# A change to a kernel

A Trainium2 kernel in raw Bass. Each change is traced through the code before it is run; then its result is given, and at the end why.

## The reference

~~~python
import numpy as np
import jax
import jax.numpy as jnp
def _softmax(x, axis=-1):
    return jax.nn.softmax(x, axis=axis)
def _gelu(x):
    return jax.nn.gelu(x, approximate=True)
def _silu(x):
    return jax.nn.silu(x)
def _sigmoid(x):
    return jax.nn.sigmoid(x)
def _layernorm(x, axis=-1, eps=1e-05):
    m = jnp.mean(x, axis=axis, keepdims=True)
    v = jnp.var(x, axis=axis, keepdims=True)
    return (x - m) / jnp.sqrt(v + eps)
def _scatter_add(tgt, idx, src, axis=0):
    return tgt.at[idx].add(src)
def _segment_sum(src, seg, n):
    return jax.ops.segment_sum(src, seg, n)
kernel_name = 'mk_adaln_d1_jaxref_r8_b6ec93'
def setup_inputs(seed: int=0):
    np.random.seed(seed)
    _w = jnp.asarray
    def _L0_attn_setup():
        import jax, jax.numpy as jnp
        import numpy as np
        EMB = 128
        NQ = 16
        NKV = 4
        D = 64
        B, S = (1, 256)
        ROPE_BASE = 10000.0
        def _rotary(t):
            d = t.shape[-1]
            inv_freq = 1.0 / ROPE_BASE ** (jnp.arange(0, d, 2, dtype=jnp.float32) / d)
            pos = jnp.arange(t.shape[1], dtype=jnp.float32)
            ang = pos[:, None] * inv_freq[None, :]
            cos = jnp.concatenate([jnp.cos(ang), jnp.cos(ang)], axis=-1)[None, :, None, :]
            sin = jnp.concatenate([jnp.sin(ang), jnp.sin(ang)], axis=-1)[None, :, None, :]
            x1, x2 = (t[..., :d // 2], t[..., d // 2:])
            t_rot = jnp.concatenate([-x2, x1], axis=-1)
            return t * cos + t_rot * sin
        key = jax.random.key(seed)
        ks = jax.random.split(key, 5)
        std = 0.02
        return {'x': jax.random.normal(ks[0], (B, S, EMB), jnp.float32), 'Wq': jax.random.normal(ks[1], (EMB, NQ * D), jnp.float32) * std, 'bq': jnp.zeros((NQ * D,), jnp.float32), 'Wk': jax.random.normal(ks[2], (EMB, NKV * D), jnp.float32) * std, 'bk': jnp.zeros((NKV * D,), jnp.float32), 'Wv': jax.random.normal(ks[3], (EMB, NKV * D), jnp.float32) * std, 'bv': jnp.zeros((NKV * D,), jnp.float32), 'Wo': jax.random.normal(ks[4], (NQ * D, EMB), jnp.float32) * std, 'bo': jnp.zeros((EMB,), jnp.float32)}
    _L0_attn_in = _L0_attn_setup()
    def _L0_ffn_setup():
        import jax, jax.numpy as jnp
        import numpy as np
        W_SCALE = 0.02
        TOP_K = 2
        key = jax.random.key(seed)
        ks = jax.random.split(key, 5)
        B, S, H, I, E = (2, 128, 128, 512, 8)
        return {'x': jax.random.normal(ks[0], (B, S, H), dtype=jnp.float32), 'gate': jax.random.normal(ks[1], (H, E), dtype=jnp.float32) * W_SCALE, 'experts_w1': jax.random.normal(ks[2], (E, H, I), dtype=jnp.float32) * W_SCALE, 'experts_w2': jax.random.normal(ks[3], (E, I, H), dtype=jnp.float32) * W_SCALE, 'experts_w3': jax.random.normal(ks[4], (E, H, I), dtype=jnp.float32) * W_SCALE}
    _L0_ffn_in = _L0_ffn_setup()
    _L0_c = _w((lambda *s: np.random.randn(*s).astype(np.float32) * 0.05)(1, 128))
    _L0_wmod = _w((lambda *s: np.random.randn(*s).astype(np.float32) * 0.05)(128, 6 * 128) * 128 ** (-0.5))
    _d = {'L0_attn_x': _L0_attn_in['x'], 'L0_attn_Wq': _L0_attn_in['Wq'], 'L0_attn_bq': _L0_attn_in['bq'], 'L0_attn_Wk': _L0_attn_in['Wk'], 'L0_attn_bk': _L0_attn_in['bk'], 'L0_attn_Wv': _L0_attn_in['Wv'], 'L0_attn_bv': _L0_attn_in['bv'], 'L0_attn_Wo': _L0_attn_in['Wo'], 'L0_attn_bo': _L0_attn_in['bo'], 'L0_ffn_gate': _L0_ffn_in['gate'], 'L0_ffn_experts_w1': _L0_ffn_in['experts_w1'], 'L0_ffn_experts_w2': _L0_ffn_in['experts_w2'], 'L0_ffn_experts_w3': _L0_ffn_in['experts_w3'], 'L0_c': _L0_c, 'L0_wmod': _L0_wmod}
    _x0 = _d['L0_attn_x']
    _d['L0_attn_x'] = jax.random.normal(jax.random.fold_in(jax.random.key(seed), 1), (1, 2048, 128), dtype=_x0.dtype)
    del _x0
    return _d
def reference(L0_attn_x, L0_attn_Wq, L0_attn_bq, L0_attn_Wk, L0_attn_bk, L0_attn_Wv, L0_attn_bv, L0_attn_Wo, L0_attn_bo, L0_ffn_gate, L0_ffn_experts_w1, L0_ffn_experts_w2, L0_ffn_experts_w3, L0_c, L0_wmod):
    def _L0_attn_ref(x, Wq, bq, Wk, bk, Wv, bv, Wo, bo):
        import jax, jax.numpy as jnp
        import numpy as np
        EMB = 128
        NQ = 16
        NKV = 4
        D = 64
        B, S = (1, 256)
        ROPE_BASE = 10000.0
        def _rotary(t):
            d = t.shape[-1]
            inv_freq = 1.0 / ROPE_BASE ** (jnp.arange(0, d, 2, dtype=jnp.float32) / d)
            pos = jnp.arange(t.shape[1], dtype=jnp.float32)
            ang = pos[:, None] * inv_freq[None, :]
            cos = jnp.concatenate([jnp.cos(ang), jnp.cos(ang)], axis=-1)[None, :, None, :]
            sin = jnp.concatenate([jnp.sin(ang), jnp.sin(ang)], axis=-1)[None, :, None, :]
            x1, x2 = (t[..., :d // 2], t[..., d // 2:])
            t_rot = jnp.concatenate([-x2, x1], axis=-1)
            return t * cos + t_rot * sin
        b, s, _ = x.shape
        g = NQ // NKV
        q = (x @ Wq + bq).reshape(b, s, NQ, D)
        k = (x @ Wk + bk).reshape(b, s, NKV, D)
        v = (x @ Wv + bv).reshape(b, s, NKV, D)
        q = _rotary(q)
        k = _rotary(k)
        qg = q.reshape(b, s, NKV, g, D)
        scale = 1.0 / jnp.sqrt(jnp.float32(D))
        logits = jnp.einsum('bqhgd,bkhd->bhgqk', qg, k) * scale
        causal = jnp.tril(jnp.ones((s, s), bool))
        logits = jnp.where(causal, logits, jnp.float32(-1e+30))
        w = jax.nn.softmax(logits, axis=-1)
        out = jnp.einsum('bhgqk,bkhd->bqhgd', w, v).reshape(b, s, NQ * D)
        return out @ Wo + bo
    def _L0_ffn_ref(x, gate, experts_w1, experts_w2, experts_w3):
        import jax, jax.numpy as jnp
        import numpy as np
        W_SCALE = 0.02
        TOP_K = 2
        E = experts_w1.shape[0]
        router_logits = jnp.einsum('bsh,he->bse', x, gate)
        routing_weights, selected = jax.lax.top_k(router_logits, TOP_K)
        routing_weights = jax.nn.softmax(routing_weights, axis=-1)
        onehot = jax.nn.one_hot(selected, E, dtype=x.dtype)
        tok_w = jnp.einsum('bsk,bske->bse', routing_weights, onehot)
        g = jnp.einsum('bsh,ehi->ebsi', x, experts_w1)
        u = jnp.einsum('bsh,ehi->ebsi', x, experts_w3)
        hid = jax.nn.silu(g) * u
        eo = jnp.einsum('ebsi,eih->ebsh', hid, experts_w2)
        out = jnp.einsum('ebsh,bse->bsh', eo, tok_w)
        return out
    x = L0_attn_x
    mod = (_silu(L0_c) @ L0_wmod).reshape(L0_c.shape[0], 6, 1, -1)
    sa, ca, ga, sb, cb, gb = (mod[:, 0], mod[:, 1], mod[:, 2], mod[:, 3], mod[:, 4], mod[:, 5])
    ga = (2 * (ga >= 0) - 1) * jnp.maximum(jnp.abs(ga), 0.25)
    gb = (2 * (gb >= 0) - 1) * jnp.maximum(jnp.abs(gb), 0.25)
    h = _layernorm(x, axis=-1) * (1 + ca) + sa
    x = x + ga * _L0_attn_ref(h, L0_attn_Wq, L0_attn_bq, L0_attn_Wk, L0_attn_bk, L0_attn_Wv, L0_attn_bv, L0_attn_Wo, L0_attn_bo)
    h = _layernorm(x, axis=-1) * (1 + cb) + sb
    x = x + gb * _L0_ffn_ref(h, L0_ffn_gate, L0_ffn_experts_w1, L0_ffn_experts_w2, L0_ffn_experts_w3)
    return x
_drawn_inputs = setup_inputs
def setup_inputs(seed=0):
    import zlib
    import numpy as np
    out = dict(_drawn_inputs(seed))
    spreads = {'L0_attn_bq': (0.0, 0.8),
     'L0_attn_bk': (0.0, 0.8),
     'L0_attn_bv': (0.0, 0.536),
     'L0_attn_bo': (0.0, 0.323)}
    factors = {'L0_attn_Wq': 8.0,
     'L0_attn_Wk': 8.0,
     'L0_attn_Wv': 8.0,
     'L0_attn_Wo': 3.813,
     'L0_ffn_gate': 8.0,
     'L0_ffn_experts_w1': 8.0,
     'L0_ffn_experts_w2': 8.0,
     'L0_ffn_experts_w3': 8.0}
    for name, (base, spread) in spreads.items():
        noise = np.random.default_rng([zlib.crc32(name.encode()), seed]).standard_normal(out[name].shape)
        drawn = base * np.exp(spread * noise) if base else spread * noise
        out[name] = jnp.asarray(drawn.astype(out[name].dtype))
    for name, factor in factors.items():
        out[name] = (out[name] * factor).astype(out[name].dtype)
    return out
~~~

## The kernel

This version passes the check below. Parts that the changes do not touch are left out, as marked.

~~~python
from contextlib import ExitStack
import numpy as np
import concourse.bass as bass
from concourse import mybir
ALU = mybir.AluOpType
ACT = mybir.ActivationFunctionType
AX = mybir.AxisListType
F32 = mybir.dt.float32
F32R = mybir.dt.float32r
BF16 = mybir.dt.bfloat16
P = 128
BANK = 512
HEAD = 64
HALF = HEAD // 2
# ... lines 15 to 17 left out
ROPE_BASE = 10000.0
def rotary_tables(tokens):
    inv_freq = (1.0 / np.float32(ROPE_BASE) ** (np.arange(0, HEAD, 2, dtype=np.float32) / np.float32(HEAD)))
# ... lines 21 to 32 stand in the diff
    }
def block_kernel(nc, x_in, Wq, bq, Wk, bk, Wv, bv, Wo, bo, gate, w1, w2, w3, c, wmod,
                 cos, sin, ident_in, causal_in, out):
    T, E = x_in.shape[1], x_in.shape[2]
    GROUPS = Wk.shape[1] // HEAD
    QH = Wq.shape[1] // HEAD // GROUPS
    PAIRS = QH // 2
    TILES = T // P
    QK = (QH + 1) * HEAD
    QKV = QK + HEAD
    NX, INNER = w1.shape[0], w1.shape[2]
    IT = INNER // P
    SLOT_TILES = 2 * TILES + NX
    SLOT_QUADS, Y_ROWS = 4, 8
    ROW = E + 4
    W_FIRST, W_STEP, FIRST, TOKEN = range(E, ROW)
    Y_SPACE = 3 * T + SLOT_TILES * P
# ... lines 50 to 55 stand in the diff
    assert E == P and SCALE == 0.125 and QH == 4
    PAIR_STEPS = range(CHUNKS * PAIRS)
    N_J = CHUNKS * PAIRS
# ... lines 59 to 107 left out
    before = np.cumsum([0.0] + [weight(x) for x in main])
# ... lines 109 to 112 left out
        before[k] = before[k - 1]
    def place(items, lo, hi):
        at = [begin[int(x)] + (x % 1) * (begin[int(x) + 1] - begin[int(x)]) for x in (lo, hi)]
# ... lines 116 to 141 left out
    last_pair = [
        place(diag_steps(5), 6.05, 6.1), place(tail_steps(5), 6.15, 6.5),
        place([("ln_stats", 0)], 6.54, 6.55), place([("ln_scale", 0)], 6.59, 6.6),
        place([("ln_turn", r) for r in range(CHUNKS - 1)], 6.66, 6.72),
        place([("router", 0)], 6.76, 6.78), place([("count", 0)], 6.9, 6.92),
        place([("send", t) for t in range(EARLY)], 6.95, 7.9), place([("weights", e) for e in range(EARLY_LOWS)], 7.2, 7.6),
        place(diag_steps(7), 8.01, 8.38), place(tail_steps(7)[:-1], 8.4, 9.0),
    ]
    def group_order(*more):
        return [y for items in ([(float(b), x) for b, x in zip(before, main) if x[0] != "gap"], [(begin[end], x) for x in pending],
# ... lines 152 to 158 stand in the diff
    for k in range(2 * TB + 2):
        i = TILES + k
# ... lines 161 to 166 stand in the diff
            maxima_first = maxima_first[n:]
    steps = of_group(lead_in, -1)
    placed = []
    for g in range(GROUPS):
        order = group_order(*(next_group if g < GROUPS - 1 else last_pair))
        at = [(p + g * begin[end], x) for (p, _), x in zip(order, of_group([x for _, x in order], g))]
# ... lines 173 to 211 left out
    with ExitStack() as ctx:
        def sb(name, shape, dt=F32):
            return ctx.enter_context(nc.sbuf_tensor(name, shape, dt))
        def sem(name):
            return ctx.enter_context(nc.semaphore(name))
        PS = ctx.enter_context(nc.psum_tensor("PS", [P, 8, BANK], F32))
        SCORES, RING, AV = 0, 2, 6
        ident = sb("ident", [P, P])
# ... lines 220 to 228 left out
        hT = in_lower(TILES, P)
        wqkv, bqkv = in_lower(GROUPS, QKV), in_lower(GROUPS, QKV)
        cos_sb, sin_sb = in_lower(TILES, HALF), in_lower(TILES, HEAD)
# ... lines 232 to 236 left out
        c_sb = sb("c_sb", [P, 1])
        ones = sb("ones", [P, HEAD])
        gate_sb = sb("gate_sb", [P, NX])
        modcol = sb("modcol", [P, 4])
        gates = sb("gates", [P, 2, E])
        XA = sb("XA", [P, TILES, E])
        stats = sb("stats", [P, TILES, 6])
        moments = sb("moments", [P, TILES, 2])
        rstd = sb("rstd", [P, TILES])
# ... lines 246 to 249 left out
        at = 0
# ... lines 251 to 268 left out
        inv_cols = sb("inv_cols", [P, BANK // 32])
# ... lines 270 to 273 left out
        X = full[:, 0].rearrange("p a b -> p (a b)").rearrange("p (i e) -> p i e", e=E)
        flat = full[:, :].rearrange("p q a b -> p (q a b)")
        normed = flat[:, 3 * TB * BANK:4 * TB * BANK].rearrange("p (i e) -> p i e", e=E)
        wmod_sb = full[:, 1].rearrange("p a b -> p (a b)")[:, 0:6 * E]
        causal = full[:, 2, 0, 0:2 * P].rearrange("p (a b) -> p a b", b=P)
# ... lines 279 to 296 left out
        rows_late = in_full(TB * ROW).rearrange("p (i e) -> p i e", e=ROW)
# ... lines 298 to 302 left out
        rows_early = lower[:, rows_early_at:rows_early_at + EARLY * ROW].rearrange("p (i e) -> p i e", e=ROW)
# ... lines 304 to 329 left out
        TABLES = [tables_of(lower[:, beats_at:hT_early_at]), tables_of(in_full(EARLY * NX * NX))]
# ... lines 331 to 336 left out
        mask16 = sb("mask16", [P, EARLY, NX], BF16)
        slot_of = sb("slot_of", [P, 2, TILES], mybir.dt.uint32)
        expert_of = sb("expert_of", [P, SLOT_TILES], mybir.dt.int32)
# ... lines 340 to 347 stand in the diff
        norm_transposed, hT_ready = sem("norm_transposed"), sem("hT_ready")
        q_scaled, masks_ready, modcol_ready = sem("q_scaled"), sem("masks_ready"), sem("modcol_ready")
        proj_added, pool_chain, rotated_ready, pool_added = (
            sem("proj_added"), sem("pool_chain"), sem("rotated_ready"), sem("pool_added"))
        ring_filled, ring_act, ring_dve, vector_chain = (
            sem("ring_filled"), sem("ring_act"), sem("ring_dve"), sem("vector_chain"))
        max_ready, scores_ready, probs_ready, pv_done = (
            sem("max_ready"), sem("scores_ready"), sem("probs_ready"), sem("pv_done"))
        diag_added, sum_ready, attn_ready = sem("diag_added"), sem("sum_ready"), sem("attn_ready")
        quad_added = sem("quad_added")
        pads_ready = sem("pads_ready")
        parts_ready, low_ready, q_max_ready = sem("parts_ready"), sem("low_ready"), sem("q_max_ready")
        router_filled, logits_ready, exp_logits = sem("router_filled"), sem("logits_ready"), sem("exp_logits")
        ld_w13 = [sem("ld_w13_%d" % e) for e in range(NX)]
        ld_w2 = sem("ld_w2")
        w_rounded, low_pool, low_dve = sem("w_rounded"), sem("low_pool"), sem("low_dve")
        out_added, late_filled, late_taken = sem("out_added"), sem("late_filled"), sem("late_taken")
        masks16_ready = sem("masks16_ready")
        numbered, blank_ready = sem("numbered"), sem("blank_ready")
        chosen, counted, slots_ready, owners_ready = (
            sem("chosen"), sem("counted"), sem("slots_ready"), sem("owners_ready"))
        cleared, scattered, fetched = sem("cleared"), sem("scattered"), [sem("fetched%d" % k) for k in range(SLOT_QUADS)]
        x_turned, x_scaled, x_rounded, x_split = sem("x_turned"), sem("x_scaled"), sem("x_rounded"), sem("x_split")
        gu_filled, silu_ready, hidden_ready = sem("gu_filled"), sem("silu_ready"), sem("hidden_ready")
        hidden_turned, hidden_copied = sem("hidden_turned"), sem("hidden_copied")
        y_filled, y_copied = sem("y_filled"), sem("y_copied")
        written = [sem("written%d" % k) for k in range(Y_ROWS)]
        back_ready, ld_y = sem("back_ready"), [sem("ld_y%d" % k) for k in range(CHUNKS)]
        y_added = sem("y_added")
# ... lines 377 to 382 stand in the diff
        TURN_BANK, LATE_BANK = AV, AV + 1
        assert LAST % 2 == 1
        POOL_LOWS, DVE_LOWS = range(EARLY_LOWS, NX - 2), range(NX - 2, NX)
        BATCH = [(range(EARLY), rows_early), (range(EARLY, TILES), rows_late)]
# ... lines 387 to 394 left out
        QUADS_OF_SLOTS = -(-SLOT_TILES // TB)
        def quad_tiles(n):
# ... lines 397 to 412 stand in the diff
            sp.wait_ge(q_max_ready, n.number["low"])
            def load_raw(e):
                for a, w in enumerate((w1, w3)):
                    sp.dma_start(raw[:, e, a, :], w[e]).then_inc(ld_w13[e], 16)
            for e in range(FIRST_RAW):
                load_raw(e)
            sp.wait_ge(slots_ready, 1)
            sp.wait_ge(owners_ready, 1)
            for e in range(FIRST_RAW, NEXT_RAW):
                load_raw(e)
            sp.wait_ge(scattered, 2 * EARLY * 16)
            for e in range(NEXT_RAW, NX):
                load_raw(e)
            sp.wait_ge(pv_done, n.number["pv"])
            sp.wait_ge(diag_added, n.number["diagsum"] // 2)
            sp.dma_start(w2_sb, w2.rearrange("x (t p) e -> p x t e", p=P)).then_inc(ld_w2, 16)
            def fetch(k):
                tiles = quad_tiles(k)
# ... lines 431 to 434 left out
            sp.wait_ge(ring_filled, n.slot_at["rowsum", LAST - 1] + 1)
            sp.wait_ge(pool_added, n.at["poolsum", LAST, 1, 1] + 1)
            for q in range(QUADS_OF_SLOTS):
                if q >= SLOT_QUADS:
                    sp.wait_ge(x_turned, q - SLOT_QUADS + 1)
                    sp.wait_ge(back_ready, q - SLOT_QUADS + 1)
                if q == EARLY_SLOTS // TB:
                    sp.wait_ge(scattered, 2 * TILES * 16)
                fetch(q)
            for k in range(Y_ROWS):
                sp.wait_ge(written[k], len(range(k, SLOT_TILES, Y_ROWS)) * 16)
# ... lines 446 to 450 left out
            for ch in range(CHUNKS):
                sp.wait_ge(y_added, ch + 1)
                sp.dma_start(out[0].rearrange("(i p) e -> p i e", p=P)[:, ch * TB:(ch + 1) * TB],
                             XA[:, ch * TB:(ch + 1) * TB]).then_inc(stored, 16)
            sp.wait_ge(stored, CHUNKS * 16)
        @block.gpsimd
        def _(pool):
# ... lines 458 to 462 left out
            nc.gpsimd.memset(k_split[:, :, 1, HEAD:HEAD + 1].bitcast(F32), 1.0)
            nc.gpsimd.memset(k_split[:, :, 1, HEAD + 1:P].bitcast(F32), 0.0)
            nc.gpsimd.memset(q_max[:, :, :, :, HEAD + 1:P].bitcast(F32), 0.0)
            for r in range(1, TB):
                nc.gpsimd.memset(diag[:, :, r, 0:r * P], 0.0)
            nc.gpsimd.memset(ones[:], 1.0).then_inc(pads_ready, 1)
            nc.gpsimd.iota(slot_of[:, 0, :].bitcast(mybir.dt.int32), [[P, TILES]], base=0, channel_multiplier=1)
            nc.gpsimd.iota(back_to[:].bitcast(mybir.dt.int32), [[P, SLOT_TILES]], base=2 * T, channel_multiplier=1)
            nc.gpsimd.iota(expert_of[:], [[1, SLOT_TILES]], base=0, channel_multiplier=0)
# ... lines 472 to 478 stand in the diff
                        rotary(x)
                    elif x[0] == "send":
                        send(x[1])
# ... lines 482 to 503 left out
                                                               diag[:, m, r + 1, r * P:BANK], ALU.add)
                        last.then_inc(pool_added, 1)
# ... lines 506 to 511 stand in the diff
                qk = qkv_sb[:, i % 2, :].rearrange("p (h n) -> p h n", n=HEAD)
                rc = rot_cos[:].rearrange("p (h n) -> p h n", n=HEAD)
                rs = rot_sin[:].rearrange("p (h n) -> p h n", n=HEAD)
                ro = rotated[:, i % 2].rearrange("p (h n) -> p h n", n=HEAD)
                halves = 2 * (QH + 1)
                link(nc.gpsimd.tensor_tensor(rot_cos[:].rearrange("p (h n) -> p h n", n=HALF),
                                             qkv_sb[:, i % 2, :].rearrange("p (h n) -> p h n", n=HALF),
                                             cos_sb[:, i:i + 1, :].broadcast_to([P, halves, HALF]), ALU.mult))
                for lo, hi in ((0, HALF), (HALF, HEAD)):
                    sn = sin_sb[:, i:i + 1, lo:hi].broadcast_to([P, QH + 1, HALF])
# ... lines 522 to 527 left out
            def send(t):
# ... lines 529 to 531 left out
                tiles, rows = BATCH[late]
                for choice in range(2):
                    nc.gpsimd.indirect_dma_start(sent.ap(), bass.IndirectOffsetOnAxis(ap=slot_of[:, choice, t:t + 1], axis=0),
                                                 rows[:, t - tiles[0], :], None).then_inc(scattered, 16)
# ... lines 536 to 540 left out
            def split_rows(q):
                width = len(quad_tiles(q)) * P
                pool.wait_ge(x_rounded, q + 1)
                nc.gpsimd.tensor_tensor(h_parts[:, q % 2, 1, 0:width], hT_full[:, q % 2, 0:width],
                                        h_parts[:, q % 2, 0, 0:width].bitcast(F32), ALU.subtract).then_inc(x_split, 1)
# ... lines 546 to 551 left out
            for k in range(SLOT_TILES):
                if k >= 2:
                    send_back(k - 2)
                if k == LATE_SEND:
                    for t in range(EARLY, TILES):
                        send(t)
                if quad_turn(k) is not None:
                    split_rows(quad_turn(k))
            send_back(SLOT_TILES - 2)
# ... lines 561 to 586 stand in the diff
                n_tiles = len(BATCH[batch][0])
                act.wait_ge(logits_ready, 1 + batch)
                nc.scalar.activation(tok_w[:, 0:n_tiles], logits[:, 0:n_tiles], ACT.Exp).then_inc(exp_logits, 1)
# ... lines 590 to 594 left out
            def ring_to(dst, key, width, shape=None):
# ... lines 596 to 630 left out
            def round_parts(x):
# ... lines 632 to 635 left out
                q = rotated[:, b % 2, 0:QH * HEAD].rearrange("p (h n) -> p h n", n=HEAD)
                k = rotated[:, b % 2, QH * HEAD:QK].unsqueeze(1).broadcast_to([P, 2, HEAD])
                nc.scalar.copy(q_split[:, b, :, 0, :], q)
                nc.scalar.copy(k_split[:, b, 0, :].rearrange("p (a n) -> p a n", a=2), k).then_inc(parts_ready, 1)
                nc.scalar.copy(q_max[:, ch % 2, b, :, 0:HEAD], q).then_inc(q_max_ready, 1)
            def walk():
# ... lines 642 to 647 stand in the diff
                        ring_to(QT[:, ch % 2, :, t * P:(t + 1) * P], ("q",) + x[1:], QH * P, QH)
                        ring_to(KT[:, :, key_at(x[1]):key_at(x[1]) + P], ("k",) + x[1:], 2 * P, 2)
                    elif x[0] == "qmax":
# ... lines 651 to 653 left out
                    elif x[0] == "ln_stats":
                        deviation(0)
                    elif x[0] == "ln_turn":
                        act.wait_ge(ring_filled, n.slot_at[x] + 1)
                        modulated(hT_early[:, x[1] * TB:(x[1] + 1) * TB, :], RING + n.slot_at[x] % RING_BANKS, 1)\
                            .then_inc(ring_act, 1)
                    elif x[0] == "router":
# ... lines 661 to 667 stand in the diff
            def turned_rows(q):
                width = len(quad_tiles(q)) * P
# ... lines 670 to 673 left out
                nc.scalar.activation(hT_full[:, q % 2, 0:width], PS[:, TURN_BANK, 0:width], ACT.Identity,
                                     bias=modcol[:, 2:3], scale=modcol[:, 3:4]).then_inc(x_scaled, 1)
                nc.scalar.activation(h_parts[:, q % 2, 0, 0:width], PS[:, TURN_BANK, 0:width], ACT.Identity,
# ... lines 677 to 683 left out
            for k in range(SLOT_TILES):
# ... lines 685 to 692 left out
                if k == LATE_TURN:
                    act.wait_ge(late_filled, 2)
                    modulated(hT_late, LATE_BANK, 1).then_inc(hT_ready, 1)
# ... lines 696 to 701 left out
        def _(dve):
# ... lines 703 to 707 left out
            def tile_stats(source, tiles):
                for i in tiles:
                    last = nc.vector.bn_stats(stats[:, i, :], source[:, i, :])
                link(last)
                for i in tiles:
                    last = nc.vector.bn_aggr(moments[:, i, :], stats[:, i, :])
                link(last)
            def variance(tiles):
                t = slice(tiles[0], tiles[-1] + 1)
                nc.vector.tensor_scalar(moments[:, t, 1], moments[:, t, 1], LN_EPS, None, ALU.add)\
                  .then_inc(var_ready, 1)
            def normalise(source, to, tiles, part):
                t = slice(tiles[0], tiles[-1] + 1)
                dve.wait_ge(std_ready, part)
                link(nc.vector.reciprocal(rstd[:, t], rstd[:, t]))
                for i in tiles:
                    last = nc.vector.tensor_scalar(to[:, i - tiles[0], 0:E], source[:, i, :], moments[:, i, 0:1],
                                                   rstd[:, i:i + 1], ALU.subtract, ALU.mult)
                    if i % TB == TB - 1:
# ... lines 727 to 732 stand in the diff
                    link(nc.vector.scalar_tensor_tensor(out=gate_abs[:], in0=gates[:], scalar=-1.0, in1=gates[:],
                                                        op0=ALU.mult, op1=ALU.max))
                    nc.vector.tensor_scalar(gate_abs[:], gate_abs[:], GATE_FLOOR, None, ALU.max)
                    link(nc.vector.tensor_scalar(gate_sign[:], ga_gb, 0.0, 2.0, ALU.is_ge, ALU.mult))
                    link(nc.vector.scalar_tensor_tensor(out=gates[:], in0=gate_sign[:], scalar=-1.0, in1=gate_abs[:],
                                                        op0=ALU.add, op1=ALU.mult))
                    nc.vector.memset(PS[:, AV + 1, :], 0.0)
                    link(nc.vector.tensor_tensor(gate_bo[:], gates[:, 0, :], bo_sb[:], ALU.mult))
                elif part == 1:
                    nc.vector.tensor_tensor(XA[:], X[:], gate_bo[:].unsqueeze(1).broadcast_to([P, TILES, E]), ALU.add)
                else:
                    for g in range(GROUPS):
# ... lines 745 to 763 stand in the diff
            vlinks = [0]
            def vlink(ins):
# ... lines 766 to 768 left out
            def step(x):
                def ring_wait(key):
# ... lines 771 to 777 stand in the diff
                    tile_stats(XA, range(EARLY))
                    variance(range(EARLY))
                    dve.wait_ge(pv_done, n.at["pv", LAST - N_J, CHUNKS - 1, TB - 1] + 1)
# ... lines 781 to 787 stand in the diff
                elif kind == "count":
                    weights(0)
                    bank = ring_wait(x)
                    early_places(PS[:, bank])
                elif kind == "weights":
                    weights_low(x[1])
                elif kind == "proj":
                    g, i = divmod(x[1], TILES)
# ... lines 796 to 803 left out
                elif kind == "low":
# ... lines 805 to 809 left out
                    nc.vector.tensor_tensor(k_split[:, b, 1, 0:HEAD], rotated[:, b % 2, QH * HEAD:QK],
                                            k_split[:, b, 0, 0:HEAD].bitcast(F32), ALU.subtract).then_inc(low_ready, 1)
                elif kind == "max":
# ... lines 813 to 815 left out
                    width = BANK if b < ch else (t + 1) * P
                    if ch == 0:
                        nc.vector.tensor_reduce(q_max[:, 0, t, 2 * (J % PAIRS) + m, HEAD:HEAD + 1],
                                                PS[:, bank, 0:width], AX.X, ALU.max, negate=True).then_inc(ring_dve, 1)
                    else:
                        nc.vector.reduce_max(part_max[:, t, b:b + 1], PS[:, bank, 0:width], AX.X).then_inc(ring_dve, 1)
# ... lines 822 to 889 left out
            dve.wait_ge(pads_ready, 1)
# ... lines 891 to 894 left out
            def tables():
# ... lines 896 to 901 left out
                nc.vector.tensor_scalar(ones16, causal16[:, 0, :], 0.0, 1.0, ALU.mult, ALU.add).then_inc(masks16_ready, 1)
# ... lines 903 to 922 left out
            def weights(batch):
                tiles, rows = BATCH[batch]
# ... lines 925 to 927 left out
                dve.wait_ge(exp_logits, 1 + batch)
# ... lines 929 to 940 left out
            def place_rows(batch, counts):
                tiles = BATCH[batch][0]
# ... lines 943 to 954 left out
                nc.vector.tensor_copy(slot_of[:, :, tiles[0]:tiles[-1] + 1], place_of[:, :, 0:nt]).then_inc(slots_ready, 1)
# ... lines 956 to 1002 left out
            def late_owners():
                tiles = range(EARLY_SLOTS, SLOT_TILES)
# ... lines 1005 to 1025 left out
            def addresses(q):
                dve.wait_ge(fetched[q % SLOT_QUADS], (q // SLOT_QUADS + 1) * 16)
                tiles = slice(quad_tiles(q)[0], quad_tiles(q)[-1] + 1)
# ... lines 1029 to 1033 left out
                nc.vector.scalar_tensor_tensor(out=back_to[:, tiles], in0=other[:, tiles], scalar=float(T), in1=tail[3],
                                               op0=ALU.mult, op1=ALU.add).then_inc(back_ready, 1)
            def y_out(k):
# ... lines 1037 to 1039 left out
                nc.vector.scalar_tensor_tensor(out=y_rows[:, k % Y_ROWS, :], in0=PS[:, y_bank(k), 0:E],
                                               scalar=weight_of[:, k:k + 1], in1=gates[:, 1, :],
                                               op0=ALU.mult, op1=ALU.mult).then_inc(y_copied, 1)
            def late(k):
                if k == LATE_OUT:
                    dve.wait_ge(late_filled, 1)
                    rows = XA[:, EARLY:TILES, :].rearrange("p a b -> p (a b)")
                    link(nc.vector.tensor_tensor(rows, rows, PS[:, LATE_BANK, :], ALU.add))
                    dve.sem_inc(late_taken, 1)
# ... lines 1049 to 1055 stand in the diff
                elif k == LATE_ROUTER + 1:
                    weights(1)
                elif k == LATE_COUNT:
# ... lines 1059 to 1080 left out
            for ch in range(CHUNKS):
                dve.wait_ge(ld_y[ch], 32)
                link(nc.vector.tensor_tensor(of_chunk(XA, ch), of_chunk(XA, ch), of_chunk(returned[:, 0], ch), ALU.add))
                nc.vector.tensor_tensor(of_chunk(XA, ch), of_chunk(XA, ch), of_chunk(returned[:, 1], ch), ALU.add)\
# ... lines 1085 to 1108 stand in the diff
                    known[id(s)] = value
                    pe.wait_ge(s, value)
            def step(x):
                def ring_bank(key):
                    k = n.slot_at[key]
                    if k >= RING_BANKS:
                        engine = n.engine_of[k - RING_BANKS]
                        need(ring_sem[engine], n.engine_of[:k - RING_BANKS + 1].count(engine))
                    return RING + k % RING_BANKS
                def taken(key):
                    if key in n.slot_at:
# ... lines 1120 to 1126 stand in the diff
                    i = x[1]
                    need(low_ready, n.at["low", i] + 1)
                    bank = ring_bank(("q", i))
                    for h in range(QH):
                        last = nc.tensor.transpose(PS[:, bank, h * P:(h + 1) * P],
                                                   q_split[:, i % TB, h].rearrange("p a b -> p (a b)").bitcast(F32),
                                                   ident[:])
                    last.then_inc(ring_filled, 1)
                    bank = ring_bank(("k", i))
                    for m in range(2):
                        last = nc.tensor.transpose(PS[:, bank, m * P:(m + 1) * P], k_split[:, i % TB, m].bitcast(F32),
                                                   ident[:])
# ... lines 1139 to 1144 stand in the diff
                    last_bank = b == ch
                    w = (t + 1) * P if last_bank else BANK
                    keys = key_at(J // N_J * TILES + b * TB)
# ... lines 1148 to 1153 left out
                elif kind == "qmax":
                    _, J, m = x
                    need(max_ready, n.at["maxed", J, m] + 1)
                    if ("low", J // PAIRS * TB + TB - 1) in n.at:
                        need(q_max_ready, n.at["low", J // PAIRS * TB + TB - 1] + 1)
                    bank = ring_bank(x)
                    for t in range(TB):
                        last = nc.tensor.transpose(PS[:, bank, t * P:(t + 1) * P],
                                                   q_max[:, J // PAIRS % 2, t, 2 * (J % PAIRS) + m, :].bitcast(F32),
                                                   ident[:])
                    last.then_inc(ring_filled, 1)
# ... lines 1165 to 1170 stand in the diff
                        need(probs_ready, k - SCORE_BANKS + 1)
                    keys = key_at(J // N_J * TILES + q * TB + r)
                    q0 = r * P if q == ch else 0
                    bank = SCORES + k % SCORE_BANKS
# ... lines 1175 to 1219 left out
                elif kind == "count":
                    need(masks16_ready, 1)
                    need(chosen, 1)
                    count(PS[:, ring_bank(x)], EARLY).then_inc(ring_filled, 1)
                elif kind == "out":
# ... lines 1225 to 1227 left out
                    for t in range(TB):
                        for j in range(PAIRS):
                            last = nc.tensor.matmul(PS[:, bank, t * P:(t + 1) * P], attnT[:, j, t * P:(t + 1) * P],
                                                    wo_sb[:, ch // CHUNKS, j, :],
                                                    start=(j == 0), stop=(j == PAIRS - 1))
                    last.then_inc(ring_filled, 1)
            def count(bank, nt):
# ... lines 1235 to 1237 left out
                for t in range(nt - 1):
                    last = nc.tensor.matmul(bank[:, (t + 1) * NX:nt * NX], ones16,
                                            mask16[:, t:t + 1, :].broadcast_to([P, nt - 1 - t, NX]),
# ... lines 1241 to 1247 stand in the diff
                pe.wait_ge(fetched[q % SLOT_QUADS], (q // SLOT_QUADS + 1) * 16)
                if q >= 1:
                    pe.wait_ge(x_rounded, q)
                for j, k in enumerate(quad_tiles(q)):
                    last = nc.tensor.transpose(PS[:, TURN_BANK, j * P:(j + 1) * P], slots[:, q % SLOT_QUADS * TB + j, 0:E], ident[:])
# ... lines 1253 to 1286 left out
            def late(k):
# ... lines 1288 to 1294 left out
                elif k == LATE_TURN:
                    pe.wait_ge(norm_ready, 2 * CHUNKS)
# ... lines 1297 to 1299 left out
                elif k == LATE_ROUTER:
                    pe.wait_ge(hT_ready, CHUNKS + 1)
# ... lines 1302 to 1315 left out
            pe.wait_ge(ring_act, n.engine_of.count("act"))
            pe.wait_ge(ring_dve, n.engine_of.count("dve"))
# ... lines 1318 to 1348 left out
    for i, (shape, dtype) in enumerate(_OUTS):
# ... lines 1350 to 1354 left out
~~~

## The check

Each version is built for the chip and then run in the instruction-level simulator with its race detector on. The run must end, and the outputs must be finite and agree with the reference within bounds. A version can fail by a data race, a semaphore race, a deadlock, NaN or inf, wrong values, a read of memory that it has not written, or a refusal by the build. The simulator fills memory that was never written with NaN and refuses most reads of bytes that still belong to an earlier tile.

## Change 1, to the kernel above

~~~diff
--- before.py
+++ after.py
@@ -21,12 +21,14 @@
     angle = np.arange(tokens, dtype=np.float32)[:, None] * inv_freq.astype(np.float32)[None, :]
     cos, sin = np.cos(angle).astype(np.float32), np.sin(angle).astype(np.float32)
     return cos, np.concatenate([-sin, sin], 1)
+def by_partition(table):
+    return np.ascontiguousarray(table.reshape(-1, P, table.shape[1]).transpose(1, 0, 2).reshape(P, -1))
 def constants(tokens):
     cos, sin = rotary_tables(tokens)
     row, col = np.arange(P)[:, None], np.arange(P)[None, :]
     return {
-        "k_cos": cos,
-        "k_sin": sin,
+        "k_cos": by_partition(cos),
+        "k_sin": by_partition(sin),
         "k_ident": np.eye(P, dtype=np.float32),
         "k_causal": np.stack([np.where(col <= row, 0.0, MASKED), np.where(row <= col, 0.0, MASKED)], 1)
         .astype(np.float32),
@@ -50,6 +52,7 @@
     TB = BANK // P
     SCORE_BANKS, RING_BANKS, KEY_SLOTS = 2, 4, 5
     CHUNKS = TILES // TB
+    LEAD = 2 * TB
     EARLY, EARLY_LOWS = TILES - TB, 3
     EARLY_SLOTS = (2 * EARLY * P - NX * (P - 1) + P - 1) // P // TB * TB
     SCALE = float(HEAD) ** -0.5
@@ -152,7 +155,7 @@
                                 *side, *more) for y in items]
     def of_group(order, g):
         per_group = {"proj": TILES, "low": TILES, "qk": TILES, "out": CHUNKS}
-        alone = ("modulation", "ln_stats", "ln_scale", "ln_turn", "router", "count", "send", "weights")
+        alone = ("modulation", "norm_x", "turn_x", "ln_stats", "ln_scale", "ln_turn", "router", "count", "send", "weights")
         return [x if x[0] in alone else (x[0], x[1] + g * per_group.get(x[0], N_J)) + x[2:] for x in order]
     lead_in = []
     maxima_first = max_steps(end) + [("qmax", end, 1)] + max_steps(end + 1) + [("qmax", end + 1, 1)]
@@ -161,6 +164,8 @@
         lead_in += [("proj", i)] * (k < 2 * TB) + [("low", i - 1)] * (0 < k <= 2 * TB) + [("qk", i - 2)] * (k > 1)
         if k % 2 and k // 2 in range(1, 4):
             lead_in.append(("modulation", k // 2 - 1))
+        if k == 2:
+            lead_in += [("norm_x", 0), ("turn_x", 2), ("turn_x", 3)]
         if k > TB + 1:
             n = len(maxima_first) // TB if k < 2 * TB + 1 else len(maxima_first)
             lead_in += maxima_first[:n]
@@ -340,8 +345,9 @@
         back_to = sb("back_to", [P, SLOT_TILES], mybir.dt.uint32)
         sent = nc.dram_tensor("sent", [SLOT_TILES * P, ROW], F32)
         made = nc.dram_tensor("made", [Y_SPACE, E], F32)
-        ld_x, ld_mod, ld_const, ld_attn = (
-            sem("ld_x"), sem("ld_mod"), sem("ld_const"), sem("ld_attn"))
+        ld_x, ld_c, ld_mod, ld_ident, ld_causal = (
+            [sem("ld_x0"), sem("ld_x1")], sem("ld_c"), sem("ld_mod"), sem("ld_ident"), sem("ld_causal"))
+        ld_const, ld_first, ld_attn = sem("ld_const"), sem("ld_first"), sem("ld_attn")
         dve_chain, silu_c_ready, mod_filled, mod_ready = (
             sem("dve_chain"), sem("silu_c_ready"), sem("mod_filled"), sem("mod_ready"))
         var_ready, std_ready, norm_ready = sem("var_ready"), sem("std_ready"), sem("norm_ready")
@@ -377,6 +383,7 @@
         stored = sem("stored")
         block = ctx.enter_context(nc.Block())
         POOL_OPS = 4
+        PROJECTIONS = ((Wq, bq, slice(0, QH * HEAD)), (Wk, bk, slice(QH * HEAD, QK)), (Wv, bv, slice(QK, QKV)))
         ring_sem = {"act": ring_act, "dve": ring_dve}
         n = Counts(steps)
         LAST = GROUPS * N_J - 1
@@ -397,16 +404,25 @@
             return range(n * TB, min((n + 1) * TB, SLOT_TILES))
         @block.sync
         def _(sp):
-            sp.dma_start(X[:], x_in[0].rearrange("(i p) e -> p i e", p=P)).then_inc(ld_x, 16)
+            def load_x(tiles, landed):
+                sp.dma_start(X[:, tiles], x_in[0].rearrange("(i p) e -> p i e", p=P)[:, tiles]).then_inc(landed, 16)
+            load_x(slice(0, LEAD), ld_x[0])
             sp.dma_start(wmod_sb[:], wmod).then_inc(ld_mod, 16)
-            sp.dma_start(c_sb[:], c.rearrange("a e -> e a")).then_inc(ld_mod, 16)
-            sp.dma_start(ident[:], ident_in).then_inc(ld_const, 16)
-            sp.dma_start(causal[:], causal_in).then_inc(ld_const, 16)
+            load_x(slice(LEAD, TILES), ld_x[1])
+            sp.dma_start(causal[:], causal_in).then_inc(ld_causal, 16)
             sp.dma_start(bo_sb[:], bo.partition_broadcast(P)).then_inc(ld_const, 16)
+            sp.dma_start(gate_sb[:], gate).then_inc(ld_const, 16)
             sp.dma_start(wo_sb[:], Wo.rearrange("(g j p) e -> p g j e", p=P, j=PAIRS))\
               .then_inc(ld_const, 16)
-            sp.dma_start(gate_sb[:], gate).then_inc(ld_const, 16)
+            for w, b, at in PROJECTIONS:
+                width = at.stop - at.start
+                sp.dma_start(wqkv[:, 1:GROUPS, at], w.rearrange("e (g n) -> e g n", g=GROUPS)[:, 1:GROUPS]).then_inc(ld_attn, 16)
+                sp.dma_start(bqkv[:, 1:GROUPS, at], b[width:GROUPS * width].rearrange("(g n) -> g n", n=width)
+                             .partition_broadcast(P)).then_inc(ld_attn, 16)
+            sp.dma_start(cos_sb[:, LEAD:TILES], cos.rearrange("p (i d) -> p i d", d=HALF)[:, LEAD:TILES]).then_inc(ld_attn, 16)
+            sp.dma_start(sin_sb[:, LEAD:TILES], sin.rearrange("p (i d) -> p i d", d=HEAD)[:, LEAD:TILES]).then_inc(ld_attn, 16)
             sp.wait_ge(blank_ready, 1)
+            sp.wait_ge(ld_attn, 128)
             sp.dma_start(sent.ap().rearrange("(k p) e -> p k e", p=P),
                          blank[:]).then_inc(cleared, 16)
             sp.wait_ge(low_ready, n.number["low"])
@@ -472,7 +488,7 @@
             nc.gpsimd.memset(blank[:, :, 0:TOKEN], 0.0).then_inc(numbered, 1)
             pool.wait_ge(numbered, 1)
             nc.gpsimd.tensor_copy(blank[:, :, TOKEN], back_to[:].bitcast(mybir.dt.int32)).then_inc(blank_ready, 1)
-            pool.wait_ge(ld_attn, 128)
+            pool.wait_ge(ld_first, 128)
             def walk():
                 for x in n.order:
                     if x[0] == "proj":
@@ -506,6 +522,8 @@
             def rotary(x):
                 i = x[1] % TILES
                 pool.wait_ge(proj_added, n.at[x] + 1)
+                if n.at[x] == LEAD:
+                    pool.wait_ge(ld_attn, 128)
                 if n.at[x] >= 2:
                     pool.wait_ge(low_ready, n.at[x] - 1)
                     pool.wait_ge(q_max_ready, n.at[x] - 1)
@@ -561,26 +579,36 @@
             send_back(SLOT_TILES - 1)
         @block.scalar
         def _(act):
-            for w, b, at in ((Wq, bq, slice(0, QH * HEAD)), (Wk, bk, slice(QH * HEAD, QK)), (Wv, bv, slice(QK, QKV))):
-                act.dma_start(wqkv[:, 0:GROUPS, at], w.rearrange("e (g n) -> e g n", g=GROUPS)).then_inc(ld_attn, 16)
-                act.dma_start(bqkv[:, 0:GROUPS, at], b.rearrange("(g n) -> g n", g=GROUPS).partition_broadcast(P))\
-                   .then_inc(ld_attn, 16)
-            act.dma_start(cos_sb[:], cos.rearrange("(i p) d -> p i d", p=P)).then_inc(ld_attn, 16)
-            act.dma_start(sin_sb[:], sin.rearrange("(i p) d -> p i d", p=P)).then_inc(ld_attn, 16)
-            act.wait_ge(ld_mod, 32)
+            act.dma_start(c_sb[:], c.rearrange("a e -> e a")).then_inc(ld_c, 16)
+            act.dma_start(ident[:], ident_in).then_inc(ld_ident, 16)
+            for w, b, at in PROJECTIONS:
+                width = at.stop - at.start
+                act.dma_start(wqkv[:, 0, at], w[:, 0:width]).then_inc(ld_first, 16)
+                act.dma_start(bqkv[:, 0, at], b[0:width].partition_broadcast(P)).then_inc(ld_first, 16)
+            act.dma_start(cos_sb[:, 0:LEAD], cos.rearrange("p (i d) -> p i d", d=HALF)[:, 0:LEAD]).then_inc(ld_first, 16)
+            act.dma_start(sin_sb[:, 0:LEAD], sin.rearrange("p (i d) -> p i d", d=HEAD)[:, 0:LEAD]).then_inc(ld_first, 16)
+            act.wait_ge(ld_c, 16)
             nc.scalar.activation(silu_c[:], c_sb[:, 0:1].broadcast_to([P, P]), ACT.Silu).then_inc(silu_c_ready, 1)
-            act.wait_ge(var_ready, 1)
-            nc.scalar.activation(rstd[:], moments[:, :, 1], ACT.Sqrt).then_inc(std_ready, 1)
+            act.wait_ge(pads_ready, 1)
+            nc.scalar.activation(inv_cols[:, 0:1], ones[:, 0:1], ACT.Sqrt)
+            def deviation_of_x(batch):
+                t = slice(batch * LEAD, (batch + 1) * LEAD)
+                act.wait_ge(var_ready, 1 + batch)
+                nc.scalar.activation(rstd[:, t], moments[:, t, 1], ACT.Sqrt).then_inc(std_ready, 1)
+            deviation_of_x(0)
             act.wait_ge(modcol_ready, 1)
             def modulated(to, bank, k):
                 return nc.scalar.activation(to.rearrange("p a b -> p (a b)"), PS[:, bank, :], ACT.Identity,
                                             bias=modcol[:, 2 * k:2 * k + 1], scale=modcol[:, 2 * k + 1:2 * k + 2])
-            for r in range(CHUNKS):
+            def modulated_x(r):
                 act.wait_ge(norm_transposed, r + 1)
-                modulated(hT[:, r * TB:(r + 1) * TB, :], r, 0).then_inc(hT_ready, 1)
+                modulated(hT[:, r * TB:(r + 1) * TB, :], r % SCORE_BANKS, 0).then_inc(hT_ready, 1)
+            for r in range(LEAD // TB):
+                modulated_x(r)
+            deviation_of_x(1)
             def deviation(batch):
                 tiles = BATCH[batch][0]
-                act.wait_ge(var_ready, 2 + batch)
+                act.wait_ge(var_ready, 3 + batch)
                 nc.scalar.activation(rstd[:, tiles[0]:tiles[-1] + 1], moments[:, tiles[0]:tiles[-1] + 1, 1], ACT.Sqrt)\
                   .then_inc(std_ready, 1)
             def exp_of_logits(batch):
@@ -642,6 +670,8 @@
                 for x in n.order:
                     if x[0] == "low":
                         round_parts(x)
+                    elif x[0] == "turn_x":
+                        modulated_x(x[1])
                     elif x[0] == "qk":
                         i = x[1] % TILES
                         ch, t = divmod(i, TB)
@@ -661,7 +691,6 @@
                         exp_of_logits(0)
                     elif x[0] == "weights":
                         weights_rounded(x[1])
-            act.wait_ge(pads_ready, 1)
             walk()
             for e in range(EARLY_LOWS, NX):
                 weights_rounded(e)
@@ -727,6 +756,10 @@
                         last.then_inc(norm_ready, 1)
             def modulation(part):
                 if part == 0:
+                    dve.wait_ge(ld_const, 48)
+                    dve.wait_ge(ld_attn, 128)
+                    scale_queries(slice(1, GROUPS))
+                    dve.wait_ge(q_scaled, 2)
                     dve.wait_ge(mod_filled, 2)
                     ga_gb = PS[:, AV:AV + 2, 2 * E:3 * E]
                     link(nc.vector.tensor_copy(gates[:], ga_gb))
@@ -745,19 +778,25 @@
                         last = nc.vector.tensor_tensor(wo_sb[:, g], wo_sb[:, g],
                                                        gates[:, 0:1, :].broadcast_to([P, PAIRS, E]), ALU.mult)
                     last.then_inc(mod_ready, 1)
-            dve.wait_ge(ld_x, 16)
-            tile_stats(X, range(TILES))
-            variance(range(TILES))
+            def scale_queries(groups):
+                for t in (wqkv, bqkv):
+                    q_cols = t[:, groups, 0:QH * HEAD]
+                    last = nc.vector.tensor_scalar(q_cols, q_cols, SCALE, None, ALU.mult)
+                last.then_inc(q_scaled, 1)
+            dve.wait_ge(ld_x[0], 16)
+            tile_stats(X, range(LEAD))
+            variance(range(LEAD))
             dve.wait_ge(mod_filled, 1)
             nc.vector.tensor_copy(modcol[:, 0:4:2], PS[:, 5, 0:4:2])
             nc.vector.tensor_scalar(modcol[:, 1:4:2], PS[:, 5, 1:4:2], 1.0, None, ALU.add).then_inc(modcol_ready, 1)
-            normalise(X, normed, range(TILES), 1)
-            dve.wait_ge(ld_attn, 128)
-            for t in (wqkv, bqkv):
-                q_cols = t[:, 0:GROUPS, 0:QH * HEAD]
-                last = nc.vector.tensor_scalar(q_cols, q_cols, SCALE, None, ALU.mult)
-            last.then_inc(q_scaled, 1)
-            dve.wait_ge(ld_const, 80)
+            normalise(X, normed, range(LEAD), 1)
+            dve.wait_ge(ld_first, 128)
+            scale_queries(slice(0, 1))
+            dve.wait_ge(ld_x[1], 16)
+            tile_stats(X, range(LEAD, TILES))
+            variance(range(LEAD, TILES))
+            dve.wait_ge(ld_ident, 16)
+            dve.wait_ge(ld_causal, 16)
             nc.vector.tensor_copy(ident16[:], ident[:])
             nc.vector.tensor_copy(causal16[:], causal[:]).then_inc(masks_ready, 1)
             dve.wait_ge(q_scaled, 1)
@@ -771,7 +810,9 @@
                     dve.wait_ge(ring_filled, n.slot_at[key] + 1)
                     return RING + n.slot_at[key] % RING_BANKS
                 kind = x[0]
-                if kind == "modulation":
+                if kind == "norm_x":
+                    normalise(X, normed[:, LEAD:TILES], range(LEAD, TILES), 2)
+                elif kind == "modulation":
                     modulation(x[1])
                 elif kind == "ln_stats":
                     dve.wait_ge(ring_dve, n.emptied(("out", GROUPS * CHUNKS - 2))[1])
@@ -781,7 +822,7 @@
                     dve.wait_ge(ring_filled, n.slot_at["k", GROUPS * TILES - 1] + 1)
                     tables()
                 elif kind == "ln_scale":
-                    normalise(XA, rows_early, range(EARLY), 2)
+                    normalise(XA, rows_early, range(EARLY), 3)
                 elif kind == "router":
                     bank = ring_wait(x)
                     ranks(0, PS[:, bank, 0:EARLY * NX], ring_dve)
@@ -1049,7 +1090,7 @@
                     tile_stats(XA, range(EARLY, TILES))
                     variance(range(EARLY, TILES))
                 elif k == LATE_OUT + 1:
-                    normalise(XA, rows_late, range(EARLY, TILES), 3)
+                    normalise(XA, rows_late, range(EARLY, TILES), 4)
                 elif k == LATE_ROUTER:
                     dve.wait_ge(late_filled, 3)
                     ranks(1, PS[:, LATE_BANK, 0:TB * NX], late_taken)
@@ -1085,24 +1126,27 @@
                   .then_inc(y_added, 1)
         @block.tensor
         def _(pe):
-            pe.wait_ge(ld_mod, 32)
+            pe.wait_ge(ld_mod, 16)
             pe.wait_ge(silu_c_ready, 1)
             for col, m in enumerate((0, 1, 3, 4)):
                 last = nc.tensor.matmul(PS[:, 5, col:col + 1], wmod_sb[:, m * E:(m + 1) * E], silu_c[:, 0:1],
                                         start=True, stop=True)
             last.then_inc(mod_filled, 1)
+            pe.wait_ge(ld_ident, 16)
+            def turn_x(r):
+                pe.wait_ge(norm_ready, r + 1)
+                if r >= SCORE_BANKS:
+                    pe.wait_ge(hT_ready, r - SCORE_BANKS + 1)
+                for t in range(TB):
+                    last = nc.tensor.transpose(PS[:, r % SCORE_BANKS, t * P:(t + 1) * P], normed[:, r * TB + t, :], ident[:])
+                last.then_inc(norm_transposed, 1)
+            for r in range(LEAD // TB):
+                turn_x(r)
             for m in range(2):
                 last = nc.tensor.matmul(PS[:, AV + m, 0:3 * E], silu_c[:], wmod_sb[:, 3 * m * E:3 * (m + 1) * E],
                                         start=True, stop=True)
             last.then_inc(mod_filled, 1)
-            pe.wait_ge(ld_const, 80)
-            for r in range(CHUNKS):
-                pe.wait_ge(norm_ready, r + 1)
-                for t in range(TB):
-                    last = nc.tensor.transpose(PS[:, r, t * P:(t + 1) * P], normed[:, r * TB + t, :], ident[:])
-                last.then_inc(norm_transposed, 1)
-            pe.wait_ge(hT_ready, CHUNKS)
-            pe.wait_ge(masks_ready, 1)
+            pe.wait_ge(modcol_ready, 1)
             known = {}
             def need(s, value):
                 if known.get(id(s), 0) < value:
@@ -1120,7 +1164,11 @@
                         engine, count = n.emptied(key)
                         need(ring_sem[engine], count)
                 kind = x[0]
-                if kind == "proj":
+                if kind == "turn_x":
+                    turn_x(x[1])
+                elif kind == "proj":
+                    need(hT_ready, x[1] % TILES // TB + 1)
+                    need(q_scaled, 1 + (x[1] >= TILES))
                     nc.tensor.matmul(PS[:, ring_bank(x), 0:QKV], hT[:, x[1] % TILES, :],
                                      wqkv[:, x[1] // TILES, :], start=True, stop=True).then_inc(ring_filled, 1)
                 elif kind == "qk":
@@ -1139,6 +1187,7 @@
                     last.then_inc(ring_filled, 1)
                 elif kind == "max":
                     _, J, m, t, b = x
+                    need(masks_ready, 1)
                     taken(("k", J // PAIRS * TB + t))
                     ch, h = J % N_J // PAIRS, 2 * (J % PAIRS) + m
                     bank = ring_bank(x)
@@ -1165,6 +1214,7 @@
                 elif kind == "s":
                     _, J, q, r, m = x
                     ch, h, k = local(J), 2 * (J % PAIRS) + m, n.at[x]
+                    need(hT_ready, CHUNKS)
                     taken(("k", J // PAIRS * TB + TB - 1))
                     taken(("qmax", J, m))
                     if k >= SCORE_BANKS:
@@ -1241,7 +1291,6 @@
                                             start=False, stop=(t == nt - 2))
                 return last
             pe.wait_ge(pads_ready, 1)
-            pe.wait_ge(q_scaled, 1)
             for x in n.order:
                 step(x)
             def turn_rows(q):
~~~

### Trace

1. Hunks in order.
   - `by_partition` re-lays `k_cos`, `k_sin`. `LEAD = 2 * TB` = 8.
   - `norm_x`, `turn_x` join `alone` and enter `lead_in` at k == 2.
   - Load semaphores are split: `ld_x[0..1]`, `ld_c`, `ld_mod`, `ld_ident`, `ld_causal`, `ld_const`, `ld_first`, `ld_attn`. `PROJECTIONS` is added.
   - SP loads X in halves, groups 1..3 of `wqkv`/`bqkv`, and late cos/sin. ACT loads c, ident, group 0 and early cos/sin.
   - Pool waits `ld_first`, then `ld_attn` at projection 8.
   - ACT adds an early `pads_ready` wait, a Sqrt into `inv_cols`, `deviation_of_x` and `modulated_x` on banks 0/1. `deviation` waits `3 + batch`.
   - DVE splits statistics and query scaling. The `normalise` part numbers shift by one.
   - PE turns chunks 0, 1 up front and 2, 3 in the walk. New `need` lines sit on `proj`, `max` and `s`. The start-up waits on `hT_ready`, `masks_ready` and `q_scaled` go, and `modcol_ready` comes.

2. Tables. T = 2048, TILES = 16. `cos` is (2048, 32), reshaped (16, 128, 32), turned to (128, 16, 32) and flattened to (128, 512). Element [p, i*32+d] is row i*128+p, which is what `"p (i d) -> p i d"` reads. Sine gives (128, 1024) with d=64. Both slices 0:8 and 8:16 are written. The code that declares the input shapes is left out.

3. Weight loads. For Wq width = 256 = n (1024/4), so `w[:, 0:256]` is group 0 and `[:, 1:GROUPS]` the others. `b[256:1024]` with n=256 gives three groups. Wk and Wv have width 64 and also fit. The destinations are disjoint. `ld_first` gets 3*2+2 = 8 increments of 16 = 128, and `ld_attn` the same. `ld_const` gets bo, gate and wo = 48. Every wait uses the full total, so no partial count can pass; the Trainium skill's DMA page says only the full count means landed data.

4. Do all readers see landed data? Pool rotates tiles 0..7 after `ld_first` 128, and `n.at[x] == LEAD` adds `ld_attn` at projection 8, the first one on tile 8, since `lead_in` emits proj 0..7. DVE waits `ld_first` before `scale_queries(slice(0, 1))`. PE projections of group 0 need `q_scaled` 1; from x[1] = 16 they need 2, incremented after DVE waited `ld_attn` 128. The K and V columns ride on the same chain. Closed.

5. PE dropped `ld_const`. `gate_sb` and `wo_sb` are its concern. DVE waits 48 at the head of `modulation(0)`, before the increment to `q_scaled` 2. PE needs that value at group 1, long before the router. `ident` has its own wait on PE before any transpose. `bo_sb` is read by DVE after 48.

6. Statistics semaphores. `var_ready`: 1 (tiles 0..7), 2 (8..15), 3 (early XA), 4 (late). ACT waits `1 + batch`, then `3 + batch`. `std_ready` 1..4 matches parts 1, 2, 3, 4. `norm_ready` rises on i = 3, 7 (2), then 11, 15 (4), then 3 for EARLY = 12 and 1 late: 8 = `2 * CHUNKS` as the late turn requires. `normed[:, LEAD:TILES]` with `i - tiles[0]` writes tile 8 at index 8. `rstd` halves are disjoint, so ACT writing 8:16 does not touch DVE reading 0:8. X halves are each waited before `tile_stats`.

7. Banks 0 and 1. Chunk 0 goes to bank 0 and chunk 1 to bank 1. Chunk 2 reuses bank 0 behind `hT_ready` 1, chunk 3 bank 1 behind `hT_ready` 2. ACT reads bank r%2 after `norm_transposed` r+1. Could a score matmul hit a bank that ACT still reads? `need(hT_ready, CHUNKS)` stands in every `s` step ahead of its write, so all four reads are complete.

8. Bank 5. It holds four modulation columns that DVE copies, and the ring reaches it with k = 3. The removed `hT_ready` wait used to imply those copies. The new `pe.wait_ge(modcol_ready, 1)` precedes the walk, and the increment is on the second DVE reader. Banks 6 and 7 are filled after the first turns; `mod_filled` 2 still precedes DVE's read and its memset.

9. Can the walk deadlock? At k = 2 the order is proj 2, low 1, qk 0, norm_x, turn_x 2, turn_x 3. DVE `norm_x` wants `std_ready` 2. ACT gives it before its walk, after `modulated_x(0)`, `modulated_x(1)` and `var_ready` 2, which DVE posts before its own walk. PE's turn 2 wants `norm_ready` 3 from that step and `hT_ready` 1, already given. ACT `turn_x` wants `norm_transposed` 3. Each of these edges points backward in the shared order. Modulation 0 comes at k = 3; its wait on `q_scaled` 2 follows its own increment.

10. ACT's earlier `pads_ready` wait. The increment stands on Pool's `memset(ones[:])`, before `ld_first` and the walk. Printed Pool lines ahead of it are memsets only; five lines at the block's start are left out. The Sqrt reads `ones` = 1 after that wait. It writes `inv_cols`, a separate tensor; ACT's following `std_ready` increment orders it before later DVE work, ACT being strict FIFO per the skill's ScalarE/TensorE queue text.

11. Overlays. `normed` is `full[:, 3]`, and now lives into the walk. X (`full[:, 0]`) was already read at k = 5 in modulation 1, so `full` is held through the lead-in. Anything written from scores follows `hT_ready` 4, hence after PE read `normed`. `causal` in `full[:, 2]` is copied before `masks_ready`, which `max` needs; scores follow maxima through `taken(("qmax", J, m))`. Whether other writes reach `full[:, 3]` before the first score, the printed lines do not show.

12. Other engines see the new kinds. ACT and Pool chains test explicit names; the PE and DVE chains are `elif` lists. `Counts` is left out, but `modulation` is likewise a kind without a ring slot. Values: group 0 of `wqkv` and `bqkv` is scaled once by `slice(0, 1)`, groups 1..3 once by `slice(1, GROUPS)`; `hT` for tile i is needed at chunk i//4+1.

13. Weighing. No step left a printed fault. The riskiest new access is the reuse of banks 0 and 1 inside the walk, closed by `pe.wait_ge(hT_ready, r - SCORE_BANKS + 1)` and `need(hT_ready, CHUNKS)`. What remains is unseen overlay of `normed` and Pool's first lines. The forecast is a pass.

Verdict before the run: it passes the check (chance of passing: 86 in 100).

### Result

The version passed the check. It also gave the right result on a Trainium2 chip.

## Why change 1 passed

A near version produced NaN or inf:

~~~text
NonfiniteError: PS has 65536 nan elements, 100%
~~~

From that version to this one:

~~~diff
--- before.py
+++ after.py
@@ -812,5 +812,5 @@
                 kind = x[0]
                 if kind == "norm_x":
-                    normalise(X, normed, range(LEAD, TILES), 2)
+                    normalise(X, normed[:, LEAD:TILES], range(LEAD, TILES), 2)
                 elif kind == "modulation":
                     modulation(x[1])
~~~

The riskiest place is the second normalisation. `normalise` writes `to[:, i - tiles[0], 0:E]`, so an index is relative to the start of its batch. Batch 0 is `range(LEAD)` and fills tiles 0 to 7 of `normed`. Batch 1 is `range(LEAD, TILES)`, i = 8 to 15, and gives offsets 0 to 7 again. Only the destination `normed[:, LEAD:TILES]` shifts these to tiles 8 to 15.

`turn_x` on PE reads `normed[:, r * TB + t, :]`. For r = 2 these are tiles 8 to 11, and for r = 3 tiles 12 to 15.

The near version passed plain `normed`. Its second batch overwrote tiles 0 to 7, and `norm_ready` still reached 3 and 4. PE then transposed tiles 8 to 15, which held the simulator's NaN fill. The message fits: `PS has 65536 nan elements, 100%` is 128 x 512, the four 128 x 128 transposes of one chunk. It names no instruction, so r = 2, the first such turn, is the likely one. The rule comes from the code's own indexing, together with the stated NaN fill of unwritten memory.

The overwrite of tiles 0 to 7 was itself ordered: `std_ready` 2 follows both `modulated_x` calls, which wait for the first two turns. The near version on a chip: not run.

The trace in hindsight. The forecast was right. Step 6 decided it: it worked out that `normed[:, LEAD:TILES]` with `i - tiles[0]` "writes tile 8 at index 8", exactly the line the near version lacks. Step 13 ranked the reuse of banks 0 and 1 as riskiest; the near run points to the offset from step 6. Step 11 left open other writes to `full[:, 3]`, and step 10 five lines at the start of the Pool block; steps 2 and 12 rested on left-out shapes and `Counts`. The passing runs in simulator and on the chip show no failure from any of these. The simulator pass alone would settle nothing about the chip.

To carry over. When one pass over tiles is split into batches, a helper writes at an index relative to its batch and the reader uses an absolute index, check that the destination slice starts at the batch's first tile, and compare it with the index the reader uses.
